# Expert tile count cut to its bound, with a partial last loop body, and the token layer norm split between VectorE and GpSimd

A Trainium2 kernel in raw Bass, reviewed for correctness before it was run.

## The reference

~~~python
import numpy as np
import jax
import jax.numpy as jnp
def _softmax(x, axis=-1):
    return jax.nn.softmax(x, axis=axis)
def _gelu(x):
    return jax.nn.gelu(x, approximate=True)
def _silu(x):
    return jax.nn.silu(x)
def _sigmoid(x):
    return jax.nn.sigmoid(x)
def _layernorm(x, axis=-1, eps=1e-05):
    m = jnp.mean(x, axis=axis, keepdims=True)
    v = jnp.var(x, axis=axis, keepdims=True)
    return (x - m) / jnp.sqrt(v + eps)
def _scatter_add(tgt, idx, src, axis=0):
    return tgt.at[idx].add(src)
def _segment_sum(src, seg, n):
    return jax.ops.segment_sum(src, seg, n)
kernel_name = 'mk_metaformer_d1_conv_nhwc512_r4_652646'
def setup_inputs(seed: int=0):
    np.random.seed(seed)
    _w = jnp.asarray
    def _rec_inputs():
        import jax
        import jax.numpy as jnp
        _gk = jax.random.key(seed)
        x = -0.000125 + 0.9999 * jax.random.normal(jax.random.fold_in(_gk, 1), (1, 32, 128, 128), jnp.float32)
        return x
    x = _rec_inputs()
    def _L0_conv_setup():
        import jax, jax.numpy as jnp
        import numpy as np
        DZ = 32
        DC = 32
        B, L = (1, 128)
        def _ln(x, w, b, eps=1e-05):
            mu = jnp.mean(x, axis=-1, keepdims=True)
            var = jnp.mean(jnp.square(x - mu), axis=-1, keepdims=True)
            return (x - mu) * jax.lax.rsqrt(var + eps) * w + b
        def _lin(x, w, b):
            return x @ w + b
        key = jax.random.key(seed)
        ks = jax.random.split(key, 32)
        s_z = 1.0 / np.sqrt(DZ)
        s_c = 1.0 / np.sqrt(DC)
        d = {'z1': jax.random.normal(ks[0], (B, DZ, L, L), jnp.float32), 'z2': jax.random.normal(ks[1], (B, DZ, L, L), jnp.float32), 'z3': jax.random.normal(ks[2], (B, DZ, L, L), jnp.float32), 'ln1_w': jnp.ones((DZ,), jnp.float32), 'ln1_b': jnp.zeros((DZ,), jnp.float32), 'ln2_w': jnp.ones((DZ,), jnp.float32), 'ln2_b': jnp.zeros((DZ,), jnp.float32), 'ln3_w': jnp.ones((DZ,), jnp.float32), 'ln3_b': jnp.zeros((DZ,), jnp.float32), 'ln5_w': jnp.ones((DC,), jnp.float32), 'ln5_b': jnp.zeros((DC,), jnp.float32)}
        names = ['l1', 'l2', 'l3', 'l4', 'g1', 'g2', 'g3', 'g4']
        for i, n in enumerate(names):
            d[n + '_w'] = jax.random.normal(ks[3 + i], (DZ, DC), jnp.float32) * s_z
            d[n + '_b'] = jnp.zeros((DC,), jnp.float32)
        d['l5_w'] = jax.random.normal(ks[11], (DC, DZ), jnp.float32) * s_c
        d['l5_b'] = jnp.zeros((DZ,), jnp.float32)
        d['g5_w'] = jax.random.normal(ks[12], (DC, DZ), jnp.float32) * s_c
        d['g5_b'] = jnp.zeros((DZ,), jnp.float32)
        return d
    _L0_conv_all = _L0_conv_setup()
    _L0_conv_in = {k: v for k, v in _L0_conv_all.items() if k in ('z2', 'z3', 'ln1_w', 'ln1_b', 'ln2_w', 'ln2_b', 'ln3_w', 'ln3_b', 'ln5_w', 'ln5_b', 'l1_w', 'l1_b', 'l2_w', 'l2_b', 'l3_w', 'l3_b', 'l4_w', 'l4_b', 'l5_w', 'l5_b', 'g1_w', 'g1_b', 'g2_w', 'g2_b', 'g3_w', 'g3_b', 'g4_w', 'g4_b', 'g5_w', 'g5_b')}
    del _L0_conv_all
    def _L0_ffn_setup():
        import jax, jax.numpy as jnp
        import numpy as np
        B, S, H, E, K = (8, 512, 128, 8, 2)
        key = jax.random.key(seed)
        ks = jax.random.split(key, 6)
        scale = 1.0 / np.sqrt(H)
        return {'x': jax.random.normal(ks[0], (B, S, H), dtype=jnp.float32), 'W_g': jax.random.normal(ks[1], (H, E), dtype=jnp.float32) * scale, 'w1': jax.random.normal(ks[2], (E, H, 4 * H), dtype=jnp.float32) * scale, 'b1': jnp.zeros((E, 4 * H), dtype=jnp.float32), 'w2': jax.random.normal(ks[3], (E, 4 * H, H), dtype=jnp.float32) * (1.0 / np.sqrt(4 * H)), 'b2': jnp.zeros((E, H), dtype=jnp.float32)}
    _L0_ffn_all = _L0_ffn_setup()
    _L0_ffn_in = {k: v for k, v in _L0_ffn_all.items() if k in ('W_g', 'w1', 'b1', 'w2', 'b2')}
    del _L0_ffn_all
    return {'x': x, 'L0_conv_z2': _L0_conv_in['z2'], 'L0_conv_z3': _L0_conv_in['z3'], 'L0_conv_ln1_w': _L0_conv_in['ln1_w'], 'L0_conv_ln1_b': _L0_conv_in['ln1_b'], 'L0_conv_ln2_w': _L0_conv_in['ln2_w'], 'L0_conv_ln2_b': _L0_conv_in['ln2_b'], 'L0_conv_ln3_w': _L0_conv_in['ln3_w'], 'L0_conv_ln3_b': _L0_conv_in['ln3_b'], 'L0_conv_ln5_w': _L0_conv_in['ln5_w'], 'L0_conv_ln5_b': _L0_conv_in['ln5_b'], 'L0_conv_l1_w': _L0_conv_in['l1_w'], 'L0_conv_l1_b': _L0_conv_in['l1_b'], 'L0_conv_l2_w': _L0_conv_in['l2_w'], 'L0_conv_l2_b': _L0_conv_in['l2_b'], 'L0_conv_l3_w': _L0_conv_in['l3_w'], 'L0_conv_l3_b': _L0_conv_in['l3_b'], 'L0_conv_l4_w': _L0_conv_in['l4_w'], 'L0_conv_l4_b': _L0_conv_in['l4_b'], 'L0_conv_l5_w': _L0_conv_in['l5_w'], 'L0_conv_l5_b': _L0_conv_in['l5_b'], 'L0_conv_g1_w': _L0_conv_in['g1_w'], 'L0_conv_g1_b': _L0_conv_in['g1_b'], 'L0_conv_g2_w': _L0_conv_in['g2_w'], 'L0_conv_g2_b': _L0_conv_in['g2_b'], 'L0_conv_g3_w': _L0_conv_in['g3_w'], 'L0_conv_g3_b': _L0_conv_in['g3_b'], 'L0_conv_g4_w': _L0_conv_in['g4_w'], 'L0_conv_g4_b': _L0_conv_in['g4_b'], 'L0_conv_g5_w': _L0_conv_in['g5_w'], 'L0_conv_g5_b': _L0_conv_in['g5_b'], 'L0_ffn_W_g': _L0_ffn_in['W_g'], 'L0_ffn_w1': _L0_ffn_in['w1'], 'L0_ffn_b1': _L0_ffn_in['b1'], 'L0_ffn_w2': _L0_ffn_in['w2'], 'L0_ffn_b2': _L0_ffn_in['b2']}
def reference(x, L0_conv_z2, L0_conv_z3, L0_conv_ln1_w, L0_conv_ln1_b, L0_conv_ln2_w, L0_conv_ln2_b, L0_conv_ln3_w, L0_conv_ln3_b, L0_conv_ln5_w, L0_conv_ln5_b, L0_conv_l1_w, L0_conv_l1_b, L0_conv_l2_w, L0_conv_l2_b, L0_conv_l3_w, L0_conv_l3_b, L0_conv_l4_w, L0_conv_l4_b, L0_conv_l5_w, L0_conv_l5_b, L0_conv_g1_w, L0_conv_g1_b, L0_conv_g2_w, L0_conv_g2_b, L0_conv_g3_w, L0_conv_g3_b, L0_conv_g4_w, L0_conv_g4_b, L0_conv_g5_w, L0_conv_g5_b, L0_ffn_W_g, L0_ffn_w1, L0_ffn_b1, L0_ffn_w2, L0_ffn_b2):
    import jax
    import jax.numpy as jnp
    def _L0_conv_ref(z1, z2, z3, ln1_w, ln1_b, ln2_w, ln2_b, ln3_w, ln3_b, ln5_w, ln5_b, l1_w, l1_b, l2_w, l2_b, l3_w, l3_b, l4_w, l4_b, l5_w, l5_b, g1_w, g1_b, g2_w, g2_b, g3_w, g3_b, g4_w, g4_b, g5_w, g5_b):
        import jax, jax.numpy as jnp
        import numpy as np
        DZ = 32
        DC = 32
        B, L = (1, 128)
        def _ln(x, w, b, eps=1e-05):
            mu = jnp.mean(x, axis=-1, keepdims=True)
            var = jnp.mean(jnp.square(x - mu), axis=-1, keepdims=True)
            return (x - mu) * jax.lax.rsqrt(var + eps) * w + b
        def _lin(x, w, b):
            return x @ w + b
        a = _ln(jnp.transpose(z1, (0, 2, 3, 1)), ln1_w, ln1_b)
        b_ = _ln(jnp.transpose(z2, (0, 2, 3, 1)), ln2_w, ln2_b)
        c = _ln(jnp.transpose(z3, (0, 2, 3, 1)), ln3_w, ln3_b)
        r = a
        z12 = _lin(a, l1_w, l1_b) * jax.nn.sigmoid(_lin(a, g1_w, g1_b))
        z13 = _lin(a, l2_w, l2_b) * jax.nn.sigmoid(_lin(a, g2_w, g2_b))
        p2 = _lin(b_, l3_w, l3_b) * jax.nn.sigmoid(_lin(b_, g3_w, g3_b))
        p3 = _lin(c, l4_w, l4_b) * jax.nn.sigmoid(_lin(c, g4_w, g4_b))
        t1 = jnp.einsum('bikc,bkjc->bijc', p2, z12)
        t2 = jnp.einsum('bikc,bjkc->bjic', p3, z13)
        z = t1 + t2
        z = jax.nn.sigmoid(_lin(r, g5_w, g5_b)) * _lin(_ln(z, ln5_w, ln5_b), l5_w, l5_b)
        z = jax.nn.elu(z)
        return jnp.transpose(z, (0, 3, 1, 2))
    def _L0_ffn_ref(x, W_g, w1, b1, w2, b2):
        import jax, jax.numpy as jnp
        import numpy as np
        B, S, H, E, K = (8, 512, 128, 8, 2)
        logits = jnp.einsum('bsh,he->bse', jax.lax.stop_gradient(x), W_g)
        probs = jax.nn.softmax(logits, axis=-1)
        top_w, top_idx = jax.lax.top_k(probs, K)
        h = jnp.einsum('bsh,ehf->bsef', x, w1) + b1
        h = jax.nn.gelu(h, approximate=False)
        expert_out = jnp.einsum('bsef,efh->bseh', h, w2) + b2
        sel = jnp.take_along_axis(expert_out, top_idx[..., None], axis=2)
        out = jnp.einsum('bskh,bsk->bsh', sel, top_w)
        return out
    def _gn(v, G=32, eps=1e-05):
        B_, H_, W_, C_ = v.shape
        g = v.reshape(B_, H_, W_, G, C_ // G)
        m = jnp.mean(g, axis=(1, 2, 4), keepdims=True)
        s = jnp.var(g, axis=(1, 2, 4), keepdims=True)
        return ((g - m) / jnp.sqrt(s + eps)).reshape(v.shape)
    def _ln_c(v, eps=1e-06):
        m = jnp.mean(v, axis=-1, keepdims=True)
        s = jnp.var(v, axis=-1, keepdims=True)
        return (v - m) / jnp.sqrt(s + eps)
    def _ln_t(v, eps=1e-05):
        m = jnp.mean(v, axis=-1, keepdims=True)
        s = jnp.var(v, axis=-1, keepdims=True)
        return (v - m) / jnp.sqrt(s + eps)
    def _to_tokens(v):
        B_, H_, W_, C_ = v.shape
        return v.reshape(B_, H_ * W_, C_)
    def _from_tokens(t, like):
        return t.reshape(like.shape)
    x = x + _L0_conv_ref(_ln_c(x), L0_conv_z2, L0_conv_z3, L0_conv_ln1_w, L0_conv_ln1_b, L0_conv_ln2_w, L0_conv_ln2_b, L0_conv_ln3_w, L0_conv_ln3_b, L0_conv_ln5_w, L0_conv_ln5_b, L0_conv_l1_w, L0_conv_l1_b, L0_conv_l2_w, L0_conv_l2_b, L0_conv_l3_w, L0_conv_l3_b, L0_conv_l4_w, L0_conv_l4_b, L0_conv_l5_w, L0_conv_l5_b, L0_conv_g1_w, L0_conv_g1_b, L0_conv_g2_w, L0_conv_g2_b, L0_conv_g3_w, L0_conv_g3_b, L0_conv_g4_w, L0_conv_g4_b, L0_conv_g5_w, L0_conv_g5_b)
    t = _to_tokens(x)
    t = t + _L0_ffn_ref(_ln_t(t), L0_ffn_W_g, L0_ffn_w1, L0_ffn_b1, L0_ffn_w2, L0_ffn_b2)
    x = _from_tokens(t, x)
    return x
_drawn_inputs = setup_inputs
def setup_inputs(seed=0):
    import zlib
    import numpy as np
    out = dict(_drawn_inputs(seed))
    spreads = {'L0_conv_ln1_w': (1.0, 0.2),
     'L0_conv_ln1_b': (0.0, 0.1),
     'L0_conv_ln2_w': (1.0, 0.2),
     'L0_conv_ln2_b': (0.0, 0.1),
     'L0_conv_ln3_w': (1.0, 0.2),
     'L0_conv_ln3_b': (0.0, 0.1),
     'L0_conv_ln5_w': (1.0, 0.2),
     'L0_conv_ln5_b': (0.0, 0.1),
     'L0_conv_l1_b': (0.0, 0.1),
     'L0_conv_l2_b': (0.0, 0.1),
     'L0_conv_l3_b': (0.0, 0.1),
     'L0_conv_l4_b': (0.0, 0.1),
     'L0_conv_l5_b': (0.0, 0.1),
     'L0_conv_g1_b': (0.0, 0.387),
     'L0_conv_g2_b': (0.0, 0.441),
     'L0_conv_g3_b': (0.0, 0.406),
     'L0_conv_g4_b': (0.0, 0.519),
     'L0_conv_g5_b': (0.0, 0.385),
     'L0_ffn_b1': (0.0, 0.304),
     'L0_ffn_b2': (0.0, 0.1)}
    factors = {}
    for name, (base, spread) in spreads.items():
        noise = np.random.default_rng([zlib.crc32(name.encode()), seed]).standard_normal(out[name].shape)
        drawn = base * np.exp(spread * noise) if base else spread * noise
        out[name] = jnp.asarray(drawn.astype(out[name].dtype))
    for name, factor in factors.items():
        out[name] = (out[name] * factor).astype(out[name].dtype)
    return out
~~~

## The kernel before

This version passed the check below.

Parts that the change does not touch are left out, as marked.

~~~python
from contextlib import ExitStack
import concourse.bass as bass
from concourse import mybir
ALU = mybir.AluOpType
ACT = mybir.ActivationFunctionType
F32 = mybir.dt.float32
BF16 = mybir.dt.bfloat16
I32 = mybir.dt.int32
AX = mybir.AxisListType
P = 128
C = 32
Q = P // C
CH = P // Q
NCH = 4
SLOTS = 10
NA = 9
GROUPS = [(0, 5), (5, 7), (7, 9), (9, 10)]
E_ = 8
F = 512
K_ = F // P
TOP = 2
TILES = 72
ROWS_ = TILES + 4
AHEAD = 8
BODY = 8
RING = 8
EPS_C, EPS = 1e-6, 1e-5
def build(nc, x, z2, z3, conv_w, conv_b, ln_p, W_g, w1, b1, w2, b2, out):
    with ExitStack() as ctx:
        def sb(name, shape, dt=F32):
            return ctx.enter_context(nc.sbuf_tensor(name, shape, dt))
        def sem(name):
            return ctx.enter_context(nc.semaphore(name))
        bank = [ctx.enter_context(nc.psum_tensor(f"bank{i}", [P, 512], F32)) for i in range(8)]
        X = sb("X", [P, C, P])
        Z23 = sb("Z23", [P, 2, C, P])
        Z2, Z3 = Z23[:, 0], Z23[:, 1]
        ZA = sb("ZA", [P, C, P])
        ZB = sb("ZB", [P, C, P])
        ZD = sb("ZD", [P, P, C])
        p2T = sb("p2T", [P, C, P])
        p3T = sb("p3T", [P, C, P])
        z12, z13 = Z2, Z3
        R = sb("R", [P, SLOTS, Q, C])
        RS = sb("RS", [P, SLOTS, Q, C])
# ... lines 46 to 48 left out
        BD = sb("BD", [P, NA, Q, C])
# ... lines 50 to 55 left out
        BB = sb("BB", [96, P], BF16)
# ... lines 57 to 64 left out
        sg = sb("sg", [P, 2, 256])
        epsc = sb("epsc", [P, 1])
        onec = sb("onec", [P, 1])
        bn = sb("bn", [P, C, 6])
        st = sb("st", [P, 8, C])
        mu = sb("mu", [P, P])
        var = sb("var", [P, P])
        rsd = sb("rsd", [P, P])
        sig5 = ZA[:].rearrange("p a b -> p (a b)").rearrange("p (j c) -> p j c", c=C)
        Zt = ZB[:].rearrange("p a b -> p (a b)").rearrange("p (j c) -> p j c", c=C)
        T5 = p2T
        elu_b = p3T[:].rearrange("p a b -> p (a b)")[:, 0:2048].rearrange("p (k n f) -> p k n f", k=2, n=2)
        um, ue = elu_b[:, 0], elu_b[:, 1]
        PARTS = [(0, 8), (8, 16), (16, 24), (24, 28), (28, 32)]
        Z1_ACT = 24
        NZ = 16
        cen_bank = [0, 1, 4, 5, 6, 7]
        proj_bank = [6, 7, 4, 5]
        BIASES = [(5, 7, 6, 0), (7, 9, 6, 256), (9, 10, 7, 0), (4, 5, 7, 128), (0, 4, 5, 0)]
        NORM = [1, 2, 3, 0, 0]
        w1s = Z2.rearrange("p c j -> p (c j)")
        w2s = Z3.rearrange("p c j -> p (c j)")
        b1r = sb("b1r", [E_ * K_, P])
        b1T = sb("b1T", [P, E_ * K_])
        b2s = sb("b2s", [P, E_ * P])
        XL = ZB
        XT = p2T
        BH = p3T[:].rearrange("p a b -> p (a b)").bitcast(BF16).rearrange("p (r n) -> p r n", n=TOP * C)
        AW = sb("AW", [P, 2, TILES, TOP * C], BF16)
        count_r = ZDf.bitcast(BF16).rearrange("p (r n) -> p r n", n=TOP * C)
        wg = sb("wg", [P, E_])
# ... lines 96 to 104 left out
        M_ = sb("M_", [P, C * E_], BF16)
# ... lines 106 to 120 left out
        XTf = XT[:].rearrange("p c i -> p (c i)")
        xg = XTf[:, 0:1024].rearrange("p (n h) -> p n h", n=RING)
        xgT = sb("xgT", [P, 2, P])
        hs = XTf[:, 1024:2048].rearrange("p (n f) -> p n f", n=2)
        hg = XTf[:, 2048:3072].rearrange("p (n f) -> p n f", n=2)
        w1t = XTf[:, 3072:4096].rearrange("p (n f) -> p n f", n=2)
        in_tile = XTf.bitcast(BF16)[:, 0:TILES * TOP * C].rearrange("p (t n) -> p t n", t=TILES)
        ys = sb("ys", [P, RING, P])
        Y1, Y2 = p2T, p3T
        xrows = nc.dram_tensor("xrows", (C * P, P), F32)
        yrows = nc.dram_tensor("yrows", ((TOP * C + TILES) * P, P), F32)
        g_in = [sem(f"g_in{i}") for i in range(RING)]
        y_in = [sem(f"y_in{i}") for i in range(10)]
        sct = [sem(f"sct{i}") for i in range(RING)]
        s = {n: sem(n) for n in (
            "w_in xr_out tbn tst trs xln txl txlc lgt rt_ rex wk rank vmm aw_set ve idx_set te_set cst b1_in b1_turned b1_set count_set "
            "ftx fxc fw1 fm1 fad fge fm2 fy fsi fgi pool_go y_scaled y_sum fin").split()}
        s |= {n: sem(n) for n in (
            "wts_in ones_set r_zero diag_in lnp_in braw_in bd_in x_in z2a_in z2b_in z3_in "
            "consts lnb_set bd_set bias_mm bsum_set b_step bb_set rs_set mh_set "
            "cenz sqz varz lnz rnz zn z_one z_plus "
            "pr2 sg2 gate2 pr3 sg3 gate3 "
            "xbn xst xrs z1 z1a z1_bias amu acen asq avar ars anorm "
            "t1 t1c t1d pra sga gata g5mm g5s tz tzc tzd ein einc "
            "t5 t5c cen5 sq5 var5 ln5 rn5 norm5 pr5 u5 um5 ue5 y5 x2 out_done").split()}
        block = ctx.enter_context(nc.Block())
        x_v = x.rearrange("a c i j -> i (a c) j")
        out_v = out.rearrange("a c i j -> i (a c) j")
        def rsqrt(act, out, v, ready, count, done, before):
            act.preload_act_table_set("natural_log_exp_and_others")
            act.wait_ge(s[ready], count)
            act.activation(out, v, ACT.Ln).then_inc(s[done], 1)
            act.wait_ge(s[done], before + 1)
            act.activation(out, out, ACT.Exp, scale=-0.5).then_inc(s[done], 1)
        def z1(eng, a, b, signal):
            eng.wait_ge(s["xrs"], 2)
            for c in range(a, b):
                eng.tensor_scalar(ZA[:, c, :], X[:, c, :], st[:, 2, c:c + 1], st[:, 6, c:c + 1],
                                  ALU.subtract, ALU.mult).then_inc(s[signal], 1)
        def elu_exp(act, n):
            act.wait_ge(s["um5"], n + 1)
            if n >= 2:
                act.wait_ge(s["y5"], n - 1)
            act.activation(ue[:, n % 2, :], um[:, n % 2, :], ACT.Exp).then_inc(s["ue5"], 1)
        def elu_add(dve, n):
            U = sig5[:, 16 * n:16 * n + 16, :].rearrange("p j c -> p (j c)")
            dve.wait_ge(s["ue5"], n + 1)
            dve.scalar_tensor_tensor(U, ue[:, n % 2, :], -1.0, U, ALU.add, ALU.max).then_inc(s["y5"], 1)
        def x_add(pool, n):
            pool.wait_ge(s["y5"], n + 1)
            xs = X[:, :, 16 * n:16 * n + 16].rearrange("p c j -> p j c")
            pool.tensor_tensor(xs, xs, sig5[:, 16 * n:16 * n + 16, :], ALU.add).then_inc(s["x2"], 1)
        def row_stats(dve, eps, tag, base):
            me, mo, ve, vo = bn[:, :, 1], bn[:, :, 4], bn[:, :, 2], bn[:, :, 5]
            dve.tensor_tensor(st[:, 0, :], me, mo, ALU.add).then_inc(s[tag], 1)
            dve.tensor_tensor(st[:, 1, :], me, mo, ALU.subtract).then_inc(s[tag], 1)
            dve.tensor_tensor(st[:, 3, :], ve, vo, ALU.add).then_inc(s[tag], 1)
            dve.wait_ge(s[tag], base + 3)
            dve.tensor_scalar(st[:, 2, :], st[:, 0, :], 0.5, None, ALU.mult)
            dve.scalar_tensor_tensor(st[:, 4, :], st[:, 1, :], 0.25, st[:, 1, :], ALU.mult, ALU.mult)\
                .then_inc(s[tag], 1)
            dve.tensor_scalar(st[:, 7, :], st[:, 3, :], 1.0 / P, eps, ALU.mult, ALU.add).then_inc(s[tag], 1)
            dve.wait_ge(s[tag], base + 5)
            dve.tensor_tensor(st[:, 5, :], st[:, 7, :], st[:, 4, :], ALU.add).then_inc(s[tag], 1)
        def past(eng, signal, r, n):
            if not isinstance(r, int) or BODY * r + n > 0:
                eng.wait_ge(signal, BODY * r + n)
        expert_of = {}
        def load_experts(eng, r, quad):
            _, vals = nc.values_load_multi_w_load_instructions(
                tile_e[0:1, bass.ds(BODY * r + 4 * quad, 4)], engines=(eng.engine,), min_val=0, max_val=E_ - 1,
                skip_runtime_bounds_check_because="the table's entries are a count of 0 to 8, cut at 7")
            for n, v in enumerate(vals):
                expert_of[4 * quad + n] = v
        def tiles(eng, experts, *stages):
            def body(r, first):
                for n in range(first, BODY):
                    if experts and n == 0:
                        load_experts(eng, r, 0)
                    if experts and n >= 0 and n % 4 == 1:
                        load_experts(eng, r, n // 4 + 1)
                    for stage, ahead in stages:
                        if not isinstance(r, int) or 0 <= BODY * r + n + ahead < TILES:
                            stage(r, n + ahead)
            if experts:
                load_experts(eng, 0, 0)
            body(0, -AHEAD)
            with eng.Fori(1, TILES // BODY - 1) as r:
                body(r, 0)
            body(TILES // BODY - 1, 0)
        def busy_work(pe, n, slots=4):
            for _ in range(n):
                pe.matmul(bank[3][:, 0:slots * P], blk[:], RS[:, 0:slots].rearrange("p s q c -> p (s q c)"),
                          start=True, stop=True)
        def logits(pe, n):
            pe.wait_ge(s["txlc"], n + 1)
            for c in range(4 * n, 4 * n + 4):
                mm = pe.matmul(bank[6][:, c * E_:(c + 1) * E_], XT[:, c, :], wg[:], start=True, stop=True)
            mm.then_inc(s["lgt"], 1)
        @block.sync
        def _(sp):
            for h in range(0, C, C // 2):
                for q in range(Q):
                    sp.dma_start(Z2[q * C:(q + 1) * C, h:h + C // 2, :], z2[0, :, q * C + h:q * C + h + C // 2, :])\
                        .then_inc(s["z2b_in" if h else "z2a_in"], 16)
            sp.wait_ge(s["r_zero"], 2)
            for q in range(Q):
                sp.dma_start(R[q * C:(q + 1) * C, :, q, :], conv_w).then_inc(s["diag_in"], 16)
            for q in range(Q):
                sp.dma_start(lnp[q * C:(q + 1) * C, :, :], ln_p).then_inc(s["lnp_in"], 16)
            sp.dma_start(braw[:, :], conv_b[NA, :].partition_broadcast(96)).then_inc(s["braw_in"], 16)
            sp.dma_start(X[:, :, :], x_v).then_inc(s["x_in"], 16)
            for q in range(Q):
                sp.dma_start(Z3[q * C:(q + 1) * C, :, :], z3[0, :, q * C:(q + 1) * C, :]).then_inc(s["z3_in"], 16)
            for q in range(Q):
                sp.dma_start(BD[q * C:(q + 1) * C, :, q, :], conv_b[0:NA, :].partition_broadcast(C))\
                    .then_inc(s["bd_in"], 16)
            sp.dma_start(b1r[:], b1.rearrange("e (k f) -> (e k) f", k=K_)).then_inc(s["b1_in"], 16)
            sp.dma_start(wg[:], W_g).then_inc(s["w_in"], 16)
            sp.dma_start(b2s[:], b2.rearrange("e h -> (e h)").partition_broadcast(P)).then_inc(s["w_in"], 16)
            sp.wait_ge(s["ein"], 8)
            sp.dma_start(w1s.rearrange("p (e f) -> p e f", e=E_), w1.rearrange("e h f -> h e f")).then_inc(s["w_in"], 16)
            sp.dma_start(w2s.rearrange("p (e k h) -> p e k h", e=E_, h=P), w2.rearrange("e (k p) h -> p e k h", p=P))\
                .then_inc(s["w_in"], 16)
            xr = xrows.ap().rearrange("(c i) j -> i c j", i=P)
            for n in range(4):
                sp.wait_ge(s["xln"], 8 * n + 8)
                sp.dma_start(xr[:, 8 * n:8 * n + 8, :], XL[:, 8 * n:8 * n + 8, :]).then_inc(s["xr_out"], 16)
            for u in range(RING):
                sp.wait_ge(sct[u], 16 * (TILES // RING))
            yr = yrows.ap()[0:TOP * C * P, :].rearrange("(k c i) j -> k i c j", k=TOP, i=P)
            for n, (a, b) in enumerate(PARTS):
                for k, Y in reversed(list(enumerate((Y1, Y2)))):
                    sp.dma_start(Y[:, a:b, :], yr[k][:, a:b, :]).then_inc(y_in[2 * n + k], 16)
            for n, (a, b) in enumerate(PARTS):
                sp.wait_ge(s["fin"], n + 1)
                sp.dma_start(out_v[:, a:b, :], X[:, a:b, :]).then_inc(s["out_done"], 16)
            sp.wait_ge(s["out_done"], 16 * len(PARTS))
        @block.gpsimd
        def _(pool):
            pool.memset(ident[:], 0.0).then_inc(s["ones_set"], 1)
            pool.wait_ge(s["ones_set"], 1)
            pool.affine_select(out=ident[:], in_=ident[:], compare_op=ALU.not_equal, fill=1.0, base=0,
                               pattern=[[-1, P]], channel_multiplier=1).then_inc(s["ones_set"], 1)
            pool.memset(onec[:], 1.0).then_inc(s["z_one"], 1)
            pool.memset(lower[:], 1.0).then_inc(s["cst"], 1)
            pool.wait_ge(s["cst"], 1)
            pool.affine_select(out=lower[:], in_=lower[:], compare_op=ALU.is_gt, fill=0.0, base=0,
                               pattern=[[1, P]], channel_multiplier=-1).then_inc(s["cst"], 1)
            imp = dict(allow_small_or_imprecise_dtypes=True)
            pool.iota(iota_w[:], pattern=[[1, P]], base=0, channel_multiplier=0, **imp).then_inc(s["cst"], 1)
            pool.iota(iota_p[:], pattern=[[0, 1]], base=0, channel_multiplier=1, **imp).then_inc(s["cst"], 1)
            pool.iota(spare[:], pattern=[[P, TILES]], base=(TOP * C + 1) * P, channel_multiplier=1, **imp)\
                .then_inc(s["cst"], 1)
            pool.iota(cnum[:], pattern=[[1, TOP * C]], base=1, channel_multiplier=0, **imp).then_inc(s["cst"], 1)
            pool.iota(w8[:], pattern=[[-1, E_]], base=E_, channel_multiplier=0, **imp).then_inc(s["cst"], 1)
            pool.iota(thr[:], pattern=[[P, C]], base=0, channel_multiplier=0, **imp).then_inc(s["cst"], 1)
            bs = bsum
            pool.wait_ge(s["bsum_set"], 1)
            pool.tensor_copy(bhi[:], bs).then_inc(s["b_step"], 1)
            pool.wait_ge(s["b_step"], 1)
            pool.tensor_tensor(bs, bs, bhi[:], ALU.subtract).then_inc(s["b_step"], 1)
            pool.wait_ge(s["b_step"], 2)
            pool.tensor_copy(bmid[:], bs).then_inc(s["b_step"], 1)
            pool.wait_ge(s["b_step"], 3)
            pool.tensor_tensor(bs, bs, bmid[:], ALU.subtract).then_inc(s["b_step"], 1)
            pool.wait_ge(s["z_one"], 1)
            for g in range(NZ):
# ... lines 289 to 291 left out
            for k in range(NCH):
                d = slice(k * CH, (k + 1) * CH)
                pool.wait_ge(s["amu"], 2 * k + 2)
                pool.tensor_tensor(ZA[:, :, d], ZA[:, :, d], mu[:, d].unsqueeze(1).to_broadcast([P, C, CH]),
                                   ALU.subtract).then_inc(s["acen"], 1)
            pool.wait_ge(s["acen"], NCH)
            pool.wait_ge(s["ars"], 2)
            pool.wait_ge(s["bb_set"], 3)
            for k in range(NCH):
                d = slice(k * CH, (k + 1) * CH)
                pool.tensor_tensor(ZD[:, d, :], ZA[:, :, d].rearrange("p c j -> p j c"),
                                   rsd[:, d].unsqueeze(2).to_broadcast([P, CH, C]), ALU.mult).then_inc(s["anorm"], 1)
            for n in range(7):
                x_add(pool, n)
            pool.wait_ge(s["ein"], 8)
            pool.iota(count_r, pattern=[[1, P], [0, TOP * C]], base=0, channel_multiplier=0, **imp)\
                .then_inc(s["count_set"], 1)
            def gather(r, n):
                pool.wait_ge(s["fgi"], BODY * r + n + 1)
                past(pool, s["ftx"], r, n - RING + 1)
                pool.sem_inc(s["pool_go"], 1)
                pool.indirect_dma_start(out=xg[:, n % RING, :], out_offset=None, in_=xrows.ap(),
                                        in_offset=bass.IndirectOffsetOnAxis(ap=gix[:, n % RING, :], axis=0))\
                    .then_inc(g_in[n % RING], 16)
            def scatter(r, n):
                pool.wait_ge(s["fsi"], BODY * r + n + 1)
                pool.wait_ge(s["fy"], BODY * r + n + 1)
                pool.sem_inc(s["pool_go"], 1)
                pool.indirect_dma_start(out=yrows.ap(), in_=ys[:, n % RING, :], in_offset=None,
                                        out_offset=bass.IndirectOffsetOnAxis(ap=six[:, n % RING, :], axis=0))\
                    .then_inc(sct[n % RING], 16)
            pool.wait_ge(s["xr_out"], 64)
            tiles(pool, False, (gather, AHEAD - 1), (scatter, 0))
        @block.tensor
        def _(pe):
            def centre(g):
                pe.wait_ge(s["z2a_in" if g < 4 else "z2b_in" if g < 8 else "z3_in"], 64)
                if g == 3:
                    pe.wait_ge(s["bsum_set"], 1)
                    pe.wait_ge(s["rs_set"], 5)
                if g >= 6:
                    pe.wait_ge(s["zn"], g - 5)
                pe.matmul(bank[cen_bank[g % 6]][:, :], cen[:], Z23[:, g // 8, 4 * (g % 8):4 * (g % 8) + 4, :]
                          .rearrange("p i j -> p (i j)"), start=True, stop=True).then_inc(s["cenz"], 1)
            pe.wait_ge(s["consts"], 1)
            centre(0)
            centre(1)
            centre(2)
# ... lines 340 to 353 left out
            def proj(z, tag, a, m, before):
                if before + m >= 4:
                    pe.wait_ge(s["gate2"], min(16, before + m - 3))
                    if before + m - 3 > 16:
                        pe.wait_ge(s["gate3"], before + m - 3 - 16)
# ... lines 359 to 371 left out
            def t1(k):
                pe.wait_ge(s["anorm"], k + 1)
                for h in range(2):
                    n = 2 * k + h
                    if n >= 2:
                        pe.wait_ge(s["t1c" if n % 2 == 0 else "t1d"], n // 2)
                    for v in range(4):
                        j0 = (4 * n + v) * 4
# ... lines 380 to 382 left out
            for k in range(NCH):
                t1(k)
            pe.wait_ge(s["b1_in"], 16)
            pe.wait_ge(s["t1c"], 4)
            pe.transpose(bank[0][:, 0:E_ * K_], b1r[:], ident[0:E_ * K_, 0:E_ * K_]).then_inc(s["b1_turned"], 1)
            for n in range(C):
                pe.wait_ge(s["t1c" if n // 4 % 2 == 0 else "t1d"], n // 8 + 1)
                if n >= 4:
                    pe.wait_ge(s["gata"], n - 3)
# ... lines 392 to 405 left out
            for n in range(-2, 8):
                if n < 6:
                    t = n + 2
                    if t >= 2:
                        pe.wait_ge(s["tzc" if t % 2 == 0 else "tzd"], t // 2)
                    else:
                        pe.wait_ge(s["b1_set"], 1)
                    for v in range(4):
                        mm = pe.transpose(bank[t % 2][:, v * P:(v + 1) * P], z13[:, 4 * t + v, :], ident[:])
                    mm.then_inc(s["tz"], 1)
                if n >= 0:
                    pe.wait_ge(s["tzc" if n % 2 == 0 else "tzd"], n // 2 + 1)
                    if n >= 4:
                        pe.wait_ge(s["einc"], n - 3)
# ... lines 420 to 425 left out
            def t5(n):
                pe.wait_ge(s["t5c"] if n else s["einc"], n if n else 8)
                for v in range(4):
                    mm = pe.transpose(bank[0][:, v * P:(v + 1) * P],
# ... lines 430 to 446 left out
                    pe.wait_ge(s["u5"], n - 1)
                o = bank[6 + n % 2]
                pe.wait_ge(s["bb_set"], 3)
                pe.matmul(o[:, :], pick3[:], BB[:, :].unsqueeze(1).to_broadcast([96, 4, P]),
                          start=True, stop=False)
                for v in range(4):
                    mm = pe.matmul(o[:, v * P:(v + 1) * P], T5[:, 4 * n + v, :], RS[:, 9].rearrange("p q c -> p (q c)"),
                                   start=False, stop=(v == 3))
                mm.then_inc(s["pr5"], 1)
            for n in range(-2, 9):
                for stage, ahead in ((t5, 2), (centre5, 1), (var5, 0), (proj5, -1)):
                    if 0 <= n + ahead < 8:
                        stage(n + ahead)
            busy_work(pe, 14)
            for n in range(8):
                pe.wait_ge(s["xln"], 4 * n + 4)
                if n >= 2:
                    pe.wait_ge(s["txlc"], n - 1)
                for v in range(4):
                    mm = pe.transpose(bank[4 + n % 2][:, v * P:(v + 1) * P], XL[:, 4 * n + v, :], ident[:])
                mm.then_inc(s["txl"], 1)
                busy_work(pe, 1, 1)
                if n == 0:
                    pe.wait_ge(s["w_in"], 64)
                else:
                    logits(pe, n - 1)
            logits(pe, 7)
            pe.wait_ge(s["wk"], 1)
            pe.wait_ge(s["mh_set"], 14)
            pe.matmul(bank[7][:, 0:256], lower[:], M_[:], start=True, stop=True)
            pe.matmul(bank[7][:, 256:512], ones[:], M_[:], start=True, stop=True).then_inc(s["rank"], 1)
            for n in range(TOP * C):
                if n % 16 == 0:
                    pe.wait_ge(s["aw_set"], 1)
                    pe.wait_ge(s["vmm"], 3 + n // 16)
                mm = pe.matmul(bank[0][:, 0:2 * TILES], BH[:, :, n], AW[:, :, :, n].rearrange("p a t -> p (a t)"),
                               start=(n == 0), stop=(n == TOP * C - 1))
            mm.then_inc(s["ve"], 1)
            pe.wait_ge(s["te_set"], 5)
            def x_turn(r, n):
                pe.wait_ge(g_in[n % RING], 16 * (BODY // RING * r + n // RING + 1))
                past(pe, s["fxc"], r, n - 1)
                pe.transpose(bank[n % 2][:, 0:P], xg[:, n % RING, :], ident[:]).then_inc(s["ftx"], 1)
            def up(r, n):
                pe.wait_ge(s["fxc"], BODY * r + n + 1)
                past(pe, s["fad"], r, n - 1)
                pe.wait_ge(s["fw1"], BODY * r + n + 1)
                for k in range(K_):
                    mm = pe.matmul(bank[2 + n % 2][:, k * P:(k + 1) * P], w1t[:, n % 2, k * P:(k + 1) * P],
                                   xgT[:, n % 2, :], start=True, stop=True)
                mm.then_inc(s["fm1"], 1)
            def down(r, n):
                e = expert_of[n]
                pe.wait_ge(s["fge"], BODY * r + n + 1)
                past(pe, s["fy"], r, n - 1)
                for k in range(K_):
# ... lines 503 to 507 left out
        def _(act):
# ... lines 509 to 542 left out
            for m in range(16):
                sigma("2", m, 0)
                if m < (C - Z1_ACT) // 2:
                    act.wait_ge(s["z1_bias"], 1)
                    for c in range(Z1_ACT + 2 * m, Z1_ACT + 2 * m + 2):
                        act.activation(ZA[:, c, :], X[:, c, :], ACT.Identity, scale=st[:, 6, c:c + 1],
                                       bias=st[:, 4, c:c + 1]).then_inc(s["z1a"], 1)
                if m in (6, 8, 10, 12):
                    k = m // 2 - 3
# ... lines 552 to 559 left out
            for n in range(0, 8, 2):
                t1_copy(n)
            act.wait_ge(s["b1_turned"], 1)
            act.activation(b1T[:], bank[0][:, 0:E_ * K_], ACT.Copy).then_inc(s["b1_set"], 1)
            for n in range(C):
                act.wait_ge(s["pra"], n + 1)
# ... lines 566 to 639 left out
        def _(dve):
# ... lines 641 to 662 left out
            for g in range(3):
                dve.tensor_scalar(blkd[:, g, :], blk[:], ldif[:, g:g + 1], None, ALU.mult).then_inc(s["lnb_set"], 1)
            dve.wait_ge(s["diag_in"], 64)
            dve.tensor_scalar(RS[:, NA], R[:, NA], lnp[:, 3, 0:1], None, ALU.mult).then_inc(s["rs_set"], 1)
            dve.wait_ge(s["braw_in"], 16)
            for n, (a, b, bk, col) in enumerate(BIASES):
# ... lines 669 to 678 left out
            for g in range(NZ):
                dve.wait_ge(s["rnz"], g + 1)
                dve.tensor_tensor(Z23[:, g // 8, 4 * (g % 8):4 * (g % 8) + 4, :].rearrange("p i j -> p (i j)"),
                                  bank[cen_bank[g % 6]][:, :], rn[:, g % 2, :], ALU.mult).then_inc(s["zn"], 1)
                if 2 <= g < 10:
                    if g == 2:
# ... lines 685 to 714 left out
            for m in range(16):
# ... lines 716 to 718 left out
                if m in (2, 4, 6, 8):
# ... lines 720 to 725 left out
                    dve.wait_ge(s["amu"], 2 * k + 1)
                    dve.tensor_scalar(mu[:, d], mu[:, d], 1.0 / C, None, ALU.mult).then_inc(s["amu"], 1)
                if m in (9, 11, 13, 15):
                    k = (m - 9) // 2
# ... lines 730 to 733 left out
                    dve.wait_ge(s["avar"], 2 * k + 1)
                    dve.tensor_scalar(var[:, d], var[:, d], 1.0 / C, EPS, ALU.mult, ALU.add).then_inc(s["avar"], 1)
            for m in range(16):
                gate(p3T, "3", m)
# ... lines 738 to 741 left out
            for n in range(C):
                dve.wait_ge(s["sga"], n + 1)
                dve.tensor_tensor(
                    Z23[:, :, :, 4 * n:4 * n + 4].rearrange("p h c j -> p h j c"),
                    bank[proj_bank[n % 4]][:, :].rearrange("p (h t j c) -> p h t j c", h=2, t=2, c=C)[:, :, 0],
                    sg[:, n % 2, :].rearrange("p (h j c) -> p h j c", h=2, c=C), ALU.mult).then_inc(s["gata"], 1)
            for n in range(1, 8, 2):
                dve.wait_ge(s["tz"], n + 1)
                dve.tensor_copy(ZDf[:, 512 * n:512 * n + 512], bank[1][:, :]).then_inc(s["tzd"], 1)
            def norm5(n):
                dve.wait_ge(s["rn5"], n + 1)
                dve.tensor_tensor(T5[:, 4 * n:4 * n + 4, :].rearrange("p a b -> p (a b)"), bank[1 + n % 3][:, :],
                                  rn[:, n % 2, :], ALU.mult).then_inc(s["norm5"], 1)
            def elu_u(n):
                dve.wait_ge(s["pr5"], n + 1)
# ... lines 757 to 759 left out
                U = sig5[:, 16 * n:16 * n + 16, :].rearrange("p j c -> p (j c)")
                dve.tensor_tensor(U, bank[6 + n % 2][:, :], U, ALU.mult).then_inc(s["u5"], 1)
                dve.wait_ge(s["u5"], n + 1)
                dve.tensor_scalar(um[:, n % 2, :], U, 0.0, None, ALU.min).then_inc(s["um5"], 1)
            for n in range(0, 10):
                if n < 8:
                    norm5(n)
                if 0 <= n - 1 < 8:
                    elu_u(n - 1)
                if 0 <= n - 2 < 8:
                    elu_add(dve, n - 2)
            x_add(dve, 7)
            dve.wait_ge(s["x2"], 8)
            for c in range(C):
                dve.bn_stats(bn[:, c, :], X[:, c, :]).then_inc(s["tbn"], 1)
            dve.wait_ge(s["tbn"], C)
            row_stats(dve, EPS, "tst", 0)
            dve.wait_ge(s["trs"], 2)
            for c in range(C):
                dve.tensor_scalar(XL[:, c, :], X[:, c, :], st[:, 2, c:c + 1], st[:, 6, c:c + 1],
                                  ALU.subtract, ALU.mult).then_inc(s["xln"], 1)
            done = [0]
            def step(ins):
                ins.then_inc(s["rt_"], 1)
                done[0] += 1
                dve.wait_ge(s["rt_"], done[0])
            def ce(k):
                return rt[:, k, :].rearrange("p (c e) -> p c e", e=E_)
            def over_e(v):
                return v.unsqueeze(2).to_broadcast([P, C, E_])
            def over_c(v):
                return v.unsqueeze(1).to_broadcast([P, C, E_])
            dve.wait_ge(s["cst"], 8)
            dve.wait_ge(s["lgt"], 8)
            L = bank[6][:, 0:256].rearrange("p (c e) -> p c e", e=E_)
            step(dve.tensor_reduce(rs_[:, 0, :], L, AX.X, ALU.max))
            step(dve.tensor_tensor(ce(0), L, over_e(rs_[:, 0, :]), ALU.subtract))
            dve.wait_ge(s["rex"], 1)
            step(dve.tensor_reduce(rs_[:, 1, :], ce(1), AX.X, ALU.add))
            step(dve.reciprocal(rs_[:, 2, :], rs_[:, 1, :]))
            step(dve.tensor_tensor(ce(2), ce(1), over_e(rs_[:, 2, :]), ALU.mult))
            for k in range(TOP):
# ... lines 802 to 807 left out
                if k + 1 < TOP:
                    step(dve.scalar_tensor_tensor(ce(3), hot, -2.0, src, ALU.mult, ALU.add))
            dve.tensor_tensor(M_[:], rt[:, 4, :], rt[:, 5, :], ALU.add).then_inc(s["wk"], 1)
            dve.wait_ge(s["rank"], 1)
            ec = [rt[:, k, :].rearrange("p (e c) -> p e c", c=C) for k in range(12)]
            step(dve.tensor_copy(ec[6], bank[7][:, 256:512].rearrange("p (c e) -> p e c", e=E_)))
# ... lines 814 to 833 left out
            def same(out, what, count, n):
                return dve.tensor_tensor(out, what.unsqueeze(1).to_broadcast([P, count, n]),
                                         count_r[:, 0:count, 0:n], ALU.is_equal)
            dve.wait_ge(s["count_set"], 1)
            same(in_tile, slota[:, 0, :], TILES, n2).then_inc(s["vmm"], 1)
            dve.wait_ge(s["vmm"], 1)
            dve.tensor_tensor(AW[:, 0], in_tile, cnum[:].unsqueeze(1).to_broadcast([P, TILES, n2]), ALU.mult)\
                .then_inc(s["vmm"], 1)
            for g in range(4):
                n = slice(g * n2 // 4, (g + 1) * n2 // 4)
                same(BH[:, :, n], slota[:, 1, n], P, n2 // 4).then_inc(s["vmm"], 1)
            dve.tensor_tensor(te, re_[:, 2, :].unsqueeze(1).to_broadcast([P, ROWS_, E_]),
                              iota_w[:, 0:ROWS_].unsqueeze(2).to_broadcast([P, ROWS_, E_]), ALU.is_le)\
                .then_inc(s["te_set"], 1)
            dve.wait_ge(s["te_set"], 1)
            dve.tensor_reduce(tef[:], te, AX.X, ALU.add).then_inc(s["te_set"], 1)
            dve.wait_ge(s["te_set"], 2)
            dve.tensor_scalar(tile_e[:], tef[:], float(E_ - 1), None, ALU.min).then_inc(s["te_set"], 1)
            dve.wait_ge(s["ve"], 1)
            step(dve.tensor_copy(vt[:, 0, :], bank[0][:, TILES:2 * TILES]))
            step(dve.scalar_tensor_tensor(vt[:, 1, :], bank[0][:, 0:TILES], float(P), vt[:, 0, :], ALU.mult, ALU.add))
            step(dve.scalar_tensor_tensor(vt[:, 2, :], vt[:, 1, :], float(P), spare[:], ALU.is_lt, ALU.mult))
            step(dve.tensor_scalar(vt[:, 3, :], vt[:, 1, :], -float(P), None, ALU.add))
            dve.tensor_tensor(idx[:, 1, :], vt[:, 3, :], vt[:, 2, :], ALU.add).then_inc(s["te_set"], 1)
            step(dve.tensor_scalar(vt[:, 5, :], vt[:, 3, :], 0.0, None, ALU.max))
            step(dve.tensor_scalar(vt[:, 4, :], vt[:, 5, :], float(C * P), -float(C * P), ALU.is_ge, ALU.mult))
            dve.tensor_tensor(idx[:, 0, :], vt[:, 5, :], vt[:, 4, :], ALU.add).then_inc(s["te_set"], 1)
            dve.wait_ge(s["te_set"], 5)
            dve.wait_ge(s["w_in"], 64)
            def gather_index(r, n):
                if not isinstance(r, int) or BODY * r + n >= RING:
                    dve.wait_ge(g_in[n % RING], 16 * (BODY // RING * r + n // RING))
                dve.tensor_copy(gix[:, n % RING, :], idx[:, 0, bass.ds(BODY * r + n, 1)]).then_inc(s["fgi"], 1)
            def scatter_index(r, n):
                if not isinstance(r, int) or BODY * r + n >= RING:
                    dve.wait_ge(sct[n % RING], 16 * (BODY // RING * r + n // RING))
                dve.tensor_copy(six[:, n % RING, :], idx[:, 1, bass.ds(BODY * r + n, 1)]).then_inc(s["fsi"], 1)
            def x_copy(r, n):
                dve.wait_ge(s["ftx"], BODY * r + n + 1)
                past(dve, s["fm1"], r, n - 1)
                dve.tensor_copy(xgT[:, n % 2, :], bank[n % 2][:, 0:P]).then_inc(s["fxc"], 1)
            def add_b1(r, n):
                e = expert_of[n]
                dve.wait_ge(s["fm1"], BODY * r + n + 1)
                past(dve, s["fge"], r, n - 1)
                dve.tensor_tensor(hs[:, n % 2, :].rearrange("p (k t) -> p k t", k=K_),
# ... lines 880 to 882 left out
            def add_b2(r, n):
                e = expert_of[n]
                dve.wait_ge(s["fm2"], BODY * r + n + 1)
                dve.tensor_tensor(ys[:, n % RING, :], bank[6 + n % 2][:, 0:P], b2s[:, bass.ds(e * P, P)], ALU.add)\
                    .then_inc(s["fy"], 1)
            tiles(dve, True, (gather_index, AHEAD), (x_copy, 2), (add_b1, 1), (scatter_index, 0), (add_b2, 0))
            for n, (a, b) in enumerate(PARTS):
                dve.wait_ge(y_in[2 * n], 16)
                for c in range(a, b):
                    dve.scalar_tensor_tensor(X[:, c, :], Y1[:, c, :], prob[:, 0, c:c + 1], X[:, c, :],
                                             ALU.mult, ALU.add).then_inc(s["y_sum"], 1)
                dve.wait_ge(s["y_sum"], b)
                dve.wait_ge(s["y_scaled"], b)
                dve.tensor_tensor(X[:, a:b, :], X[:, a:b, :], Y2[:, a:b, :], ALU.add).then_inc(s["fin"], 1)
def kernel(**inputs):
# ... lines 898 to 912 left out
    for name, a in arrays.items():
        a = np.ascontiguousarray(a)
        feeds[f"in_{name}"] = a
        args.append(nc.dram_tensor(f"in_{name}", a.shape, mybir.dt.from_np(a.dtype), kind="ExternalInput").ap())
    args.append(nc.dram_tensor("out", (1, C, P, P), F32, kind="ExternalOutput").ap())
# ... lines 918 to 921 left out
~~~

## The change

The expert stage should run only as many tiles as routing can ever need, `TOP * C + E_ - 1` = 71 instead of 72, with a shorter last body and a pipeline lead of 7. The token layer norm that fills `XL` is shared: VectorE normalises channels 0 to 23 and GpSimd channels 24 to 31, through a common helper `xl` and a new semaphore `xlp`. This takes work off VectorE on the path to the routing logits, so TensorE can begin the last transposes earlier.

~~~diff
--- before.py
+++ after.py
@@ -18,12 +18,13 @@
 E_ = 8
 F = 512
 K_ = F // P
 TOP = 2
-TILES = 72
-ROWS_ = TILES + 4
-AHEAD = 8
 BODY = 8
+TILES = TOP * C + E_ - 1
+BODIES = -(-TILES // BODY)
+ROWS_ = BODIES * BODY + 4
+AHEAD = 7
 RING = 8
 EPS_C, EPS = 1e-6, 1e-5
 def build(nc, x, z2, z3, conv_w, conv_b, ln_p, W_g, w1, b1, w2, b2, out):
     with ExitStack() as ctx:
@@ -76,8 +77,9 @@
         elu_b = p3T[:].rearrange("p a b -> p (a b)")[:, 0:2048].rearrange("p (k n f) -> p k n f", k=2, n=2)
         um, ue = elu_b[:, 0], elu_b[:, 1]
         PARTS = [(0, 8), (8, 16), (16, 24), (24, 28), (28, 32)]
         Z1_ACT = 24
+        XL_POOL = 24
         NZ = 16
         cen_bank = [0, 1, 4, 5, 6, 7]
         proj_bank = [6, 7, 4, 5]
         BIASES = [(5, 7, 6, 0), (7, 9, 6, 256), (9, 10, 7, 0), (4, 5, 7, 128), (0, 4, 5, 0)]
@@ -132,9 +134,9 @@
         g_in = [sem(f"g_in{i}") for i in range(RING)]
         y_in = [sem(f"y_in{i}") for i in range(10)]
         sct = [sem(f"sct{i}") for i in range(RING)]
         s = {n: sem(n) for n in (
-            "w_in xr_out tbn tst trs xln txl txlc lgt rt_ rex wk rank vmm aw_set ve idx_set te_set cst b1_in b1_turned b1_set count_set "
+            "w_in xr_out tbn tst trs xln xlp txl txlc lgt rt_ rex wk rank vmm aw_set ve idx_set te_set cst b1_in b1_turned b1_set count_set "
             "ftx fxc fw1 fm1 fad fge fm2 fy fsi fgi pool_go y_scaled y_sum fin").split()}
         s |= {n: sem(n) for n in (
             "wts_in ones_set r_zero diag_in lnp_in braw_in bd_in x_in z2a_in z2b_in z3_in "
             "consts lnb_set bd_set bias_mm bsum_set b_step bb_set rs_set mh_set "
@@ -155,8 +157,12 @@
         def z1(eng, a, b, signal):
             eng.wait_ge(s["xrs"], 2)
             for c in range(a, b):
                 eng.tensor_scalar(ZA[:, c, :], X[:, c, :], st[:, 2, c:c + 1], st[:, 6, c:c + 1],
+                                  ALU.subtract, ALU.mult).then_inc(s[signal], 1)
+        def xl(eng, a, b, signal):
+            for c in range(a, b):
+                eng.tensor_scalar(XL[:, c, :], X[:, c, :], st[:, 2, c:c + 1], st[:, 6, c:c + 1],
                                   ALU.subtract, ALU.mult).then_inc(s[signal], 1)
         def elu_exp(act, n):
             act.wait_ge(s["um5"], n + 1)
             if n >= 2:
@@ -193,9 +199,9 @@
             for n, v in enumerate(vals):
                 expert_of[4 * quad + n] = v
         def tiles(eng, experts, *stages):
             def body(r, first):
-                for n in range(first, BODY):
+                for n in range(first, BODY if not isinstance(r, int) else min(BODY, TILES - BODY * r)):
                     if experts and n == 0:
                         load_experts(eng, r, 0)
                     if experts and n >= 0 and n % 4 == 1:
                         load_experts(eng, r, n // 4 + 1)
@@ -204,11 +210,11 @@
                             stage(r, n + ahead)
             if experts:
                 load_experts(eng, 0, 0)
             body(0, -AHEAD)
-            with eng.Fori(1, TILES // BODY - 1) as r:
+            with eng.Fori(1, BODIES - 1) as r:
                 body(r, 0)
-            body(TILES // BODY - 1, 0)
+            body(BODIES - 1, 0)
         def busy_work(pe, n, slots=4):
             for _ in range(n):
                 pe.matmul(bank[3][:, 0:slots * P], blk[:], RS[:, 0:slots].rearrange("p s q c -> p (s q c)"),
                           start=True, stop=True)
@@ -246,9 +252,9 @@
             for n in range(4):
                 sp.wait_ge(s["xln"], 8 * n + 8)
                 sp.dma_start(xr[:, 8 * n:8 * n + 8, :], XL[:, 8 * n:8 * n + 8, :]).then_inc(s["xr_out"], 16)
             for u in range(RING):
-                sp.wait_ge(sct[u], 16 * (TILES // RING))
+                sp.wait_ge(sct[u], 16 * -(-(TILES - u) // RING))
             yr = yrows.ap()[0:TOP * C * P, :].rearrange("(k c i) j -> k i c j", k=TOP, i=P)
             for n, (a, b) in enumerate(PARTS):
                 for k, Y in reversed(list(enumerate((Y1, Y2)))):
                     sp.dma_start(Y[:, a:b, :], yr[k][:, a:b, :]).then_inc(y_in[2 * n + k], 16)
@@ -305,8 +311,10 @@
                 x_add(pool, n)
             pool.wait_ge(s["ein"], 8)
             pool.iota(count_r, pattern=[[1, P], [0, TOP * C]], base=0, channel_multiplier=0, **imp)\
                 .then_inc(s["count_set"], 1)
+            pool.wait_ge(s["trs"], 2)
+            xl(pool, XL_POOL, C, "xlp")
             def gather(r, n):
                 pool.wait_ge(s["fgi"], BODY * r + n + 1)
                 past(pool, s["ftx"], r, n - RING + 1)
                 pool.sem_inc(s["pool_go"], 1)
@@ -320,9 +328,9 @@
                 pool.indirect_dma_start(out=yrows.ap(), in_=ys[:, n % RING, :], in_offset=None,
                                         out_offset=bass.IndirectOffsetOnAxis(ap=six[:, n % RING, :], axis=0))\
                     .then_inc(sct[n % RING], 16)
             pool.wait_ge(s["xr_out"], 64)
-            tiles(pool, False, (gather, AHEAD - 1), (scatter, 0))
+            tiles(pool, False, (gather, AHEAD), (scatter, 0))
         @block.tensor
         def _(pe):
             def centre(g):
                 pe.wait_ge(s["z2a_in" if g < 4 else "z2b_in" if g < 8 else "z3_in"], 64)
@@ -458,9 +466,12 @@
                     if 0 <= n + ahead < 8:
                         stage(n + ahead)
             busy_work(pe, 14)
             for n in range(8):
-                pe.wait_ge(s["xln"], 4 * n + 4)
+                if 4 * n < XL_POOL:
+                    pe.wait_ge(s["xln"], 4 * n + 4)
+                else:
+                    pe.wait_ge(s["xlp"], 4 * n + 4 - XL_POOL)
                 if n >= 2:
                     pe.wait_ge(s["txlc"], n - 1)
                 for v in range(4):
                     mm = pe.transpose(bank[4 + n % 2][:, v * P:(v + 1) * P], XL[:, 4 * n + v, :], ident[:])
@@ -774,11 +785,9 @@
                 dve.bn_stats(bn[:, c, :], X[:, c, :]).then_inc(s["tbn"], 1)
             dve.wait_ge(s["tbn"], C)
             row_stats(dve, EPS, "tst", 0)
             dve.wait_ge(s["trs"], 2)
-            for c in range(C):
-                dve.tensor_scalar(XL[:, c, :], X[:, c, :], st[:, 2, c:c + 1], st[:, 6, c:c + 1],
-                                  ALU.subtract, ALU.mult).then_inc(s["xln"], 1)
+            xl(dve, 0, XL_POOL, "xln")
             done = [0]
             def step(ins):
                 ins.then_inc(s["rt_"], 1)
                 done[0] += 1
~~~

## The check

The check is the build for the chip, then a run in the instruction-level simulator with its race detector on. The run must end, and the outputs must be finite and agree with the reference within bounds. The ways it can end:

A. it passes
B. a data race: two accesses to the same memory (SBUF, PSUM or DRAM) that nothing orders, a PSUM bank conflict among them
C. a semaphore race: a wait that different increments can meet, or an increment or clear that is not ordered with a wait and can change what the wait sees
D. deadlock or hang: instructions wait on each other for ever, whether the build finds the cycle, the simulator stops, or the run times out
E. NaN or inf turns up in an output or on the way
F. wrong values: finite, but they differ from the reference by more than the check allows
G. a read of memory that was never written or still holds another tile's data, or an access out of bounds
H. the build refuses the kernel: no space, an operand or instruction that the hardware rules do not allow, or a check of the builder such as low-precision accumulation
I. the chip stops the program with an error

## The review, before the run

**Tile bound.** There are 8192 assignments in tiles of 128 rows over 8 experts, which is 64 tiles' worth of rows plus at most 7 more tiles because of partial ones. So 71 suffices.

**Loop shape.** `BODIES` is 9 and `ROWS_` stays 76. The `Fori` still covers r = 1 to 7, and the last body runs n = 0 to 6 (`min(8, 71 - 64)`). In the dynamic loop the bound test is skipped. Its largest index is 8·7 + 7 + 7 = 70, which is below 71, so `AHEAD = 7` fits exactly. The last `load_experts` reads rows 72 to 75 of a 76-row table. Safe.

**Gather ring.** `gather` keeps its lead of 7, and `gather_index` goes from 8 to 7. Index n+7 waits for the gather of n−1 on the same ring slot. `gather` waits for `ftx` to reach n before it overwrites the `xg` slot of tile n−1. No cycle here.

**Scatter counts.** `16 * -(-(TILES - u) // RING)` gives 9 scatters for u = 0 to 6 and 8 for u = 7, in total 71. Correct.

**Shapes.** `AW`, `in_tile`, `spare`, `yrows` and the bank 0 slices `0:2 * TILES` all follow `TILES`. 142 fp32 columns fit a bank, and `in_tile` shrinks inside its old space. Some uses are in omitted lines, but nothing visible is fixed to 72.

**Data ordering of the GpSimd half.** Pool waits `trs >= 2`, which ScalarE raises after the statistics that VectorE finishes following `x2 >= 8`. That orders all residual adds into `X`, and the earlier PE reads of `ZB` through `pr5`. VectorE and Pool write disjoint channels of `XL`. `st` is complete before `trs`. VectorE's final writes to `X` come after `xlp`, through the transposes, `txlc` and `lgt`.

**TensorE consumer.** For n = 0 to 5 it waits `xln` up to 24, and for n = 6 and 7 it waits `xlp` 4 and 8. These match 24 and 8 increments.

**Sync consumer of `XL`.** This is the least trusted place. The store to `xrows` reads the same `XL` and its loop is unchanged:

`for n in range(4):` / `sp.wait_ge(s["xln"], 8 * n + 8)`.

The thresholds are 8, 16, 24 and 32. Before, VectorE signalled `xln` once for each of the 32 channels. Now `xl(dve, 0, XL_POOL, "xln")` gives exactly 24 increments, and `xl(pool, XL_POOL, C, "xlp")` puts the other 8 on a different semaphore.

No other `xln` increment is visible. The old code's exact 32 for 32 channels makes a hidden one unlikely, since it could have let the old waits pass early.

So the fourth wait on SP can never be met. The fourth DMA is not issued and `xr_out` stops at 48. Pool then stands at `pool.wait_ge(s["xr_out"], 64)` and issues no gather.

Without gathers `g_in` never rises. TensorE stops in `x_turn`, VectorE stops in `x_copy` on `ftx`, and SP never reaches the `sct` waits or the output stores. The weights are no way around this: their DMAs are issued before the loop, so they land, but nothing they feed raises `xln`.

**Other failures that could come first.** The fourth store also has no wait on `xlp`, but it never runs, so it cannot be reported as a race. GpSimd's `tensor_scalar` with two fp32 `[P, 1]` scalars uses SBUF operands only, and the helper mirrors `z1`. One more semaphore stays under the 256 on the core, of which some are reserved. The numerics of the split are the same formula.

Chances: A 2%, B 2%, C 1%, D 92%, E 0%, F 1%, G 1%, H 1%, I 0%.

Forecast: D.

## The result

The version deadlocked.

~~~text
DeadlockException: Deadlock detected!
simulate(): machine quiescent with 13 timeline(s) still parked — deadlock:
  core 0 I-1469: parked on DeviceAcquire { device: Engine { engine: PE, component: WAIT_STAGE }, role: OTHER, parts: DeviceParts { mask: 65535, mode: 0 } }
  core 0 I-1469: parked on SemWait { wait: SyncWait { sync_type: semaphore, id: 100, ant_name: Some("g_in0"), wait_mode: sem_ge_imm, wait_value: Some(16), wait_reg: None }, receive_overhead_ns: 29 }
  core 0 I-1471: parked on DeviceAcquire { device: Engine { engine: PE, component: WAIT_STAGE }, role: OTHER, parts: DeviceParts { mask: 65535, mode: 0 } }
  core 0 I-1473: parked on DeviceAcquire { device: Engine { engine: PE, component: WAIT_STAGE }, role: OTHER, parts: DeviceParts { mask: 65535, mode: 0 } }
  core 0 I-222: parked on SemWait { wait: SyncWait { sync_type: semaphore, id: 127, ant_name: Some("xr_out"), wait_mode: sem_ge_imm, wait_value: Some(64), wait_reg: None }, receive_overhead_ns: 8 }
  core 0 I-3107: parked on SemWait { wait: SyncWait { sync_type: semaphore, id: 154, ant_name: Some("fad"), wait_mode: sem_ge_imm, wait_value: Some(1), wait_reg: None }, receive_overhead_ns: 8 }
  core 0 I-3112: parked on DeviceAcquire { device: Engine { engine: Activation, component: WAIT_STAGE }, role: OTHER, parts: DeviceParts { mask: 65535, mode: 0 } }
  core 0 I-4104: parked on SemWait { wait: SyncWait { sync_type: semaphore, id: 150, ant_name: Some("ftx"), wait_mode: sem_ge_imm, wait_value: Some(1), wait_reg: None }, receive_overhead_ns: 7 }
  core 0 I-4105: parked on DeviceAcquire { device: Engine { engine: DVE, component: WAIT_STAGE }, role: OTHER, parts: DeviceParts { mask: 65535, mode: 0 } }
  core 0 I-4107: parked on DeviceAcquire { device: Engine { engine: DVE, component: WAIT_STAGE }, role: OTHER, parts: DeviceParts { mask: 65535, mode: 0 } }
  core 0 I-5034: parked on DeviceAcquire { device: Engine { engine: DVE, component: WAIT_STAGE }, role: OTHER, parts: DeviceParts { mask: 65535, mode: 0 } }
  core 0 I-92: parked on SemWait { wait: SyncWait { sync_type: semaphore, id: 131, ant_name: Some("xln"), wait_mode: sem_ge_imm, wait_value: Some(32), wait_reg: None }, receive_overhead_ns: 0 }
  The program has branches, so an instruction said to be still to come may never run.
  Core 0: SP is stuck at I-92 (DMACopy, kernel.py:254): xln (Sem131) is 24 and must be >= 32. Everything found on this core that adds to it has run; DVE I-3982 (TensorScalarPtr, kernel.py:164) is the last in program order.
[cut]
~~~

## The repair

A later version passed the same check. Against the failing version:

~~~diff
--- before.py
+++ after.py
@@ -244,19 +244,22 @@
             sp.dma_start(b1r[:], b1.rearrange("e (k f) -> (e k) f", k=K_)).then_inc(s["b1_in"], 16)
             sp.dma_start(wg[:], W_g).then_inc(s["w_in"], 16)
             sp.dma_start(b2s[:], b2.rearrange("e h -> (e h)").partition_broadcast(P)).then_inc(s["w_in"], 16)
             sp.wait_ge(s["ein"], 8)
             sp.dma_start(w1s.rearrange("p (e f) -> p e f", e=E_), w1.rearrange("e h f -> h e f")).then_inc(s["w_in"], 16)
             sp.dma_start(w2s.rearrange("p (e k h) -> p e k h", e=E_, h=P), w2.rearrange("e (k p) h -> p e k h", p=P))\
                 .then_inc(s["w_in"], 16)
             xr = xrows.ap().rearrange("(c i) j -> i c j", i=P)
             for n in range(4):
-                sp.wait_ge(s["xln"], 8 * n + 8)
+                if 8 * n < XL_POOL:
+                    sp.wait_ge(s["xln"], 8 * n + 8)
+                else:
+                    sp.wait_ge(s["xlp"], 8 * n + 8 - XL_POOL)
                 sp.dma_start(xr[:, 8 * n:8 * n + 8, :], XL[:, 8 * n:8 * n + 8, :]).then_inc(s["xr_out"], 16)
             for u in range(RING):
                 sp.wait_ge(sct[u], 16 * -(-(TILES - u) // RING))
             yr = yrows.ap()[0:TOP * C * P, :].rearrange("(k c i) j -> k i c j", k=TOP, i=P)
             for n, (a, b) in enumerate(PARTS):
                 for k, Y in reversed(list(enumerate((Y1, Y2)))):
                     sp.dma_start(Y[:, a:b, :], yr[k][:, a:b, :]).then_inc(y_in[2 * n + k], 16)
             for n, (a, b) in enumerate(PARTS):
                 sp.wait_ge(s["fin"], n + 1)
~~~

## Why

The change moves channels 24 to 31 of `XL` from VectorE to GpSimd and gives them a new semaphore. VectorE now runs `xl(dve, 0, XL_POOL, "xln")`, which adds 24 to `xln`. GpSimd runs `xl(pool, XL_POOL, C, "xlp")`, which adds 8 to `xlp`. Before, VectorE's loop over `range(C)` added 32 to `xln`.

`XL` has two consumers in the lines shown. TensorE's transposes were updated to wait on `xln` below channel 24 and on `xlp` above. SP's stores to `xrows` were not. They still run `sp.wait_ge(s["xln"], 8 * n + 8)` for n = 0 to 3, so they ask for 8, 16, 24 and 32.

The first three waits can be met. The fourth cannot, because nothing in the program supplies the missing eight. The tool says so: SP is stuck with "xln (Sem131) is 24 and must be >= 32", and "Everything found on this core that adds to it has run".

The root is therefore a missing set of increments, with no engine holding them back:

- VectorE's `xl` stands before its expert loop in code order. The tool names a DVE instruction at line 164, inside the helper, as the last one that adds to `xln`.
- GpSimd's `xl` stands before `pool.wait_ge(s["xr_out"], 64)`. I-222 is parked on `xr_out` at 64, and the only such wait shown is this one, so GpSimd is already past its eight channels.

The other parked engines follow from SP:

1. Three stores were issued, so `xr_out` can reach only 48. That figure is arithmetic; the tool prints the wanted 64 and not the current value.
2. GpSimd waits for 64 before `tiles`, so it issues no gather.
3. TensorE waits in `x_turn` for `g_in0` at 16, which the first gather on that ring slot would add.
4. VectorE waits in `x_copy` for `ftx` at 1. With r = 0 the wait `BODY * r + n + 1` equals 1 for tile 0, and that increment belongs to TensorE's transpose.
5. I-3107 waits for `fad` at 1. The lines that use `fad` on ScalarE are left out, and the tool does not name the engine of that instruction. A stall behind VectorE's `add_b1` fits.

The repair gives SP the same branch that TensorE already has. For n = 0 to 2 the test `8 * n < XL_POOL` holds and the waits on `xln` are 8, 16 and 24. For n = 3 the code runs `sp.wait_ge(s["xlp"], 8 * n + 8 - XL_POOL)`, which is `xlp` at 8. GpSimd adds exactly 8, so the fourth store goes out and `xr_out` reaches 64.

This is a cure. The new wait names the producer of channels 24 to 31, so the store is ordered after the writes it reads. Lowering the last threshold to 24 would also end the hang, but it would leave that store unordered against GpSimd's writes (not run). The repair adds no cycle, because GpSimd's `xl` comes before its wait on `xr_out`.

The repair has one hunk, and none of its lines is unrelated. The 71 tiles, the shorter last body, `AHEAD = 7` and the new `sct` counts stay as they were, and the repaired version passed with them. They are not part of this fault. The failing run stopped before the first gather, so it did not reach the last body or the `sct` waits.

The cut part of the message is not known. The lines shown do not need it.

## On a chip

The fault would hang a chip too: SP would wait for a value that no instruction supplies, and the output stores behind that wait would never be issued. This rests on the code's counts and on the Trainium skill's page "Debugging Trainium Hangs", which gives unsatisfiable semaphore waits as a cause of kernel hangs; no chip run is shown.

## The review in hindsight

The review forecast D and found the cause. The step that decided it was to list both consumers of `XL` after the split and compare their thresholds with the new counts: "The thresholds are 8, 16, 24 and 32", against "exactly 24 increments" from `xl(dve, 0, XL_POOL, "xln")`.

It then judged the way out through left-out lines unlikely. The old loop raised `xln` 32 times for 32 channels, so a hidden increment could have let the old waits pass early.

The chain it drew matches the message: SP on `xln`, GpSimd on `xr_out` at 64, TensorE on a `g_in` semaphore, and VectorE on `ftx`. It also saw that the fourth store has no wait on `xlp`, and ranked that correctly behind the hang because the store never runs. No real flaw shows; the stalled wait on `fad` is not in its chain, but the lines that hold it are left out.

## What to carry to other kernels

When part of a producer's work moves to another engine with its own semaphore, search for every wait on the old semaphore and compare its largest threshold with the new total of increments; check too that a wait which can still be met covers the data its reader takes. A buffer may have consumers on several engines; here the TensorE transposes were updated and the SP stores were not. Repair such a wait by waiting on the semaphore of each engine whose writes are read, because a lower threshold alone lifts the hang but does not order the read after the moved writes.
